# A change to a kernel

A Trainium2 kernel in Tile for eight cores. Each change is traced through the code before it is run; then its result is given, and at the end why.

## The reference

~~~python
import numpy as np
import jax
import jax.numpy as jnp
def _softmax(x, axis=-1):
    return jax.nn.softmax(x, axis=axis)
def _gelu(x):
    return jax.nn.gelu(x, approximate=True)
def _silu(x):
    return jax.nn.silu(x)
def _sigmoid(x):
    return jax.nn.sigmoid(x)
def _layernorm(x, axis=-1, eps=1e-05):
    m = jnp.mean(x, axis=axis, keepdims=True)
    v = jnp.var(x, axis=axis, keepdims=True)
    return (x - m) / jnp.sqrt(v + eps)
def _scatter_add(tgt, idx, src, axis=0):
    return tgt.at[idx].add(src)
def _segment_sum(src, seg, n):
    return jax.ops.segment_sum(src, seg, n)
kernel_name = 'mk_macaron_d1_jaxref_r4_9c28f5'
def setup_float32(seed: int=0):
    np.random.seed(seed)
    _w = jnp.asarray
    def _L0_attn_setup():
        import jax, jax.numpy as jnp
        import numpy as np
        E = 256
        HID = 256
        H = 16
        D = HID // H
        ROPE_BASE = 10000.0
        def _rope(t):
            S = t.shape[2]
            inv_freq = 1.0 / ROPE_BASE ** (jnp.arange(0, D, 2, dtype=jnp.float32) / D)
            ang = jnp.arange(S, dtype=jnp.float32)[:, None] * inv_freq[None, :]
            cos, sin = (jnp.cos(ang), jnp.sin(ang))
            t1, t2 = (t[..., 0::2], t[..., 1::2])
            r1 = t1 * cos - t2 * sin
            r2 = t1 * sin + t2 * cos
            return jnp.stack([r1, r2], axis=-1).reshape(t.shape).astype(t.dtype)
        key = jax.random.key(0)
        ks = jax.random.split(key, 7)
        sc_in = 1.0 / np.sqrt(E)
        sc_hid = 1.0 / np.sqrt(HID)
        return {'x': jax.random.normal(ks[0], (2, 512, E), dtype=jnp.float32), 'Wq': jax.random.normal(ks[1], (HID, E), dtype=jnp.float32) * sc_in, 'Wk': jax.random.normal(ks[2], (HID, E), dtype=jnp.float32) * sc_in, 'Wv': jax.random.normal(ks[3], (HID, E), dtype=jnp.float32) * sc_in, 'bv': jax.random.normal(ks[4], (HID,), dtype=jnp.float32) * sc_in, 'Wo': jax.random.normal(ks[5], (E, HID), dtype=jnp.float32) * sc_hid, 'bo': jax.random.normal(ks[6], (E,), dtype=jnp.float32) * sc_hid}
    _L0_attn_in = _L0_attn_setup()
    def _L0_ffn_setup():
        import jax, jax.numpy as jnp
        import numpy as np
        import math
        BETA = 0.9
        THRESHOLD = 1.0
        NUM_STEPS = 5
        ALPHA = 2.0
        @jax.custom_vjp
        def spike_fn(u):
            return (u > 0).astype(u.dtype)
        def _spike_fwd(u):
            return (spike_fn(u), u)
        def _spike_bwd(u, g):
            s = jnp.pi / 2.0 * ALPHA * u
            return (g * (ALPHA / 2.0) / (1.0 + s * s),)
        spike_fn.defvjp(_spike_fwd, _spike_bwd)
        key = jax.random.key(0)
        k1, k2, k3 = jax.random.split(key, 3)
        n_embd = 256
        x = jax.random.normal(k1, (4, 512, n_embd), dtype=jnp.float32)
        W_fc = jax.random.normal(k2, (4 * n_embd, n_embd), dtype=jnp.float32) / math.sqrt(n_embd)
        W_proj = jax.random.normal(k3, (n_embd, 4 * n_embd), dtype=jnp.float32) / math.sqrt(4 * n_embd)
        return {'x': x, 'W_fc': W_fc, 'W_proj': W_proj}
    _L0_ffn_in = _L0_ffn_setup()
    _d = {'L0_attn_x': _L0_attn_in['x'], 'L0_attn_Wq': _L0_attn_in['Wq'], 'L0_attn_Wk': _L0_attn_in['Wk'], 'L0_attn_Wv': _L0_attn_in['Wv'], 'L0_attn_bv': _L0_attn_in['bv'], 'L0_attn_Wo': _L0_attn_in['Wo'], 'L0_attn_bo': _L0_attn_in['bo'], 'L0_ffn_W_fc': _L0_ffn_in['W_fc'], 'L0_ffn_W_proj': _L0_ffn_in['W_proj']}
    _x0 = _d['L0_attn_x']
    _d['L0_attn_x'] = jax.random.normal(jax.random.fold_in(jax.random.key(0), 1), (2, 2048, 256), dtype=_x0.dtype)
    del _x0
    return _d
def reference_float32(L0_attn_x, L0_attn_Wq, L0_attn_Wk, L0_attn_Wv, L0_attn_bv, L0_attn_Wo, L0_attn_bo, L0_ffn_W_fc, L0_ffn_W_proj):
    def _L0_attn_ref(x, Wq, Wk, Wv, bv, Wo, bo):
        import jax, jax.numpy as jnp
        import numpy as np
        E = 256
        HID = 256
        H = 16
        D = HID // H
        ROPE_BASE = 10000.0
        def _rope(t):
            S = t.shape[2]
            inv_freq = 1.0 / ROPE_BASE ** (jnp.arange(0, D, 2, dtype=jnp.float32) / D)
            ang = jnp.arange(S, dtype=jnp.float32)[:, None] * inv_freq[None, :]
            cos, sin = (jnp.cos(ang), jnp.sin(ang))
            t1, t2 = (t[..., 0::2], t[..., 1::2])
            r1 = t1 * cos - t2 * sin
            r2 = t1 * sin + t2 * cos
            return jnp.stack([r1, r2], axis=-1).reshape(t.shape).astype(t.dtype)
        B, S, _ = x.shape
        scale = 1.0 / np.sqrt(D)
        q = jnp.einsum('bse,he->bsh', x, Wq).reshape(B, S, H, D).transpose(0, 2, 1, 3)
        k = jnp.einsum('bse,he->bsh', x, Wk).reshape(B, S, H, D).transpose(0, 2, 1, 3)
        v = (jnp.einsum('bse,he->bsh', x, Wv) + bv).reshape(B, S, H, D).transpose(0, 2, 1, 3)
        q = _rope(q)
        k = _rope(k)
        scores = jnp.einsum('bhsd,bhtd->bhst', q, k) * scale
        causal = jnp.triu(jnp.ones((S, S), dtype=bool), k=1)
        scores = jnp.where(causal, -jnp.inf, scores)
        probs = jax.nn.softmax(scores, axis=-1)
        out = jnp.einsum('bhst,bhtd->bhsd', probs, v)
        out = out.transpose(0, 2, 1, 3).reshape(B, S, HID)
        return jnp.einsum('bsh,eh->bse', out, Wo) + bo
    def _L0_ffn_ref(x, W_fc, W_proj):
        import jax, jax.numpy as jnp
        import numpy as np
        import math
        BETA = 0.9
        THRESHOLD = 1.0
        NUM_STEPS = 5
        ALPHA = 2.0
        @jax.custom_vjp
        def spike_fn(u):
            return (u > 0).astype(u.dtype)
        def _spike_fwd(u):
            return (spike_fn(u), u)
        def _spike_bwd(u, g):
            s = jnp.pi / 2.0 * ALPHA * u
            return (g * (ALPHA / 2.0) / (1.0 + s * s),)
        spike_fn.defvjp(_spike_fwd, _spike_bwd)
        h = jnp.square(jax.nn.relu(jnp.einsum('bsd,fd->bsf', x, W_fc)))
        y = jnp.einsum('bsf,df->bsd', h, W_proj)
        def step(mem, _):
            reset = jax.lax.stop_gradient(spike_fn(mem - THRESHOLD))
            mem_new = BETA * mem + y - reset * THRESHOLD
            spk = spike_fn(mem_new - THRESHOLD)
            return (mem_new, spk)
        mem0 = jnp.zeros_like(y)
        _, spks = jax.lax.scan(step, mem0, None, length=NUM_STEPS)
        return jnp.sum(spks, axis=0) / NUM_STEPS
    x = L0_attn_x
    x = x + 0.5 * _L0_ffn_ref(_layernorm(x, axis=-1), L0_ffn_W_fc, L0_ffn_W_proj)
    x = x + _L0_attn_ref(_layernorm(x, axis=-1), L0_attn_Wq, L0_attn_Wk, L0_attn_Wv, L0_attn_bv, L0_attn_Wo, L0_attn_bo)
    x = x + 0.5 * _L0_ffn_ref(_layernorm(x, axis=-1), L0_ffn_W_fc, L0_ffn_W_proj)
    return x
_drawn_inputs = setup_float32
def setup_float32(seed=0):
    import zlib
    import numpy as np
    out = dict(_drawn_inputs(seed))
    spreads = {}
    factors = {}
    for name, (base, spread) in spreads.items():
        noise = np.random.default_rng([zlib.crc32(name.encode()), seed]).standard_normal(out[name].shape)
        drawn = base * np.exp(spread * noise) if base else spread * noise
        out[name] = jnp.asarray(drawn.astype(out[name].dtype))
    for name, factor in factors.items():
        out[name] = (out[name] * factor).astype(out[name].dtype)
    return out
def setup_inputs():
    return {k: jnp.asarray(v).astype(jnp.bfloat16) for k, v in setup_float32(0).items()}
def reference(**inputs):
    out = reference_float32(**{k: v.astype(jnp.float32) for k, v in inputs.items()})
    return jax.tree.map(lambda v: v.astype(jnp.bfloat16), out)
~~~

## The kernel

This version passes the check below.

~~~python
import ml_dtypes
import numpy as np
import concourse.bass as bass
from concourse import mybir
BF = mybir.dt.bfloat16
F32 = mybir.dt.float32
OP = mybir.AluOpType
ACT = mybir.ActivationFunctionType
AX = mybir.AxisListType
GB = 3
E = 256
NF = 1024
EPS = 1e-5
EXP_SCALE = 0.25
def input_shard_spec():
    return {}
def _spike_thresholds():
    beta, thr, steps = 0.9, 1.0, 5
    def count(y):
        m, n = 0.0, 0
        for _ in range(steps):
            reset = 1.0 if m > thr else 0.0
            m = beta * m + y - reset * thr
            n += 1 if m > thr else 0
        return n
    out = []
    for k in range(steps):
        lo, hi = 0.0, 4.0
        for _ in range(200):
            mid = 0.5 * (lo + hi)
            if count(mid) > k:
                hi = mid
            else:
                lo = mid
        out.append(float(lo))
    return out
def _rope_tables():
    h = np.arange(128) % 8
    inv = 1.0 / 10000.0 ** ((2 * h).astype(np.float64) / 16.0)
    tab = np.zeros((8, 128, 2, 2, 128), np.float32)
    for r in range(8):
        for hf in range(2):
            pos = 1024 * hf + 128 * r + np.arange(128)
            ang = (pos[None, :].astype(np.float32) * inv[:, None].astype(np.float32)).astype(np.float64)
            tab[r, :, hf, 0, :] = np.cos(ang)
            tab[r, :, hf, 1, :] = np.sin(ang)
    return tab.reshape(8 * 128, 512)
def kernel(tc, ins, outs):
    nc = tc.nc
    THR = _spike_thresholds()
    x_d, wq_d, wk_d, wv_d = ins["L0_attn_x"], ins["L0_attn_Wq"], ins["L0_attn_Wk"], ins["L0_attn_Wv"]
    bv_d, wo_d, bo_d = ins["L0_attn_bv"], ins["L0_attn_Wo"], ins["L0_attn_bo"]
    wfc_d, wpj_d = ins["L0_ffn_W_fc"], ins["L0_ffn_W_proj"]
    out_d = outs[0]
    rope_d = nc.inline_tensor(_rope_tables(), name="rope_tab")
    ident_d = nc.inline_tensor(np.eye(128).astype(ml_dtypes.bfloat16), name="ident_tab")
    pid = nc.sync.partition_id()
    import contextlib
    es = contextlib.ExitStack()
    with es:
        cst = es.enter_context(tc.tile_pool(name="cst", bufs=1))
        wk = es.enter_context(tc.tile_pool(name="wk", bufs=3))
        pp = es.enter_context(tc.tile_pool(name="pp", bufs=6))
        ps_s = es.enter_context(tc.tile_pool(name="ps_s", bufs=2, space=bass.MemoryType.PSUM))
        ps_a = es.enter_context(tc.tile_pool(name="ps_a", bufs=1, space=bass.MemoryType.PSUM))
        ps_m = es.enter_context(tc.tile_pool(name="ps_m", bufs=7 - 2 * GB, space=bass.MemoryType.PSUM))
        xs = {}
        for b in range(2):
            for hf in range(2):
                xs[b, hf] = cst.tile([128, E], BF, name=f"x_{b}_{hf}")
        def load_x(b, hf):
            nc.sync.dma_start(out=xs[b, hf][:], in_=x_d[b, bass.ds(pid * 128 + 1024 * hf, 128), :])
        ident = cst.tile([128, 128], BF, name="ident")
        wfc = cst.tile([128, 8, E], BF, name="wfc")
        wpj = cst.tile([128, 2, NF], BF, name="wpj")
        wqkv = cst.tile([128, 3, 2, E], BF, name="wqkv")
        rope = cst.tile([128, 2, 2, 128], F32, name="rope")
        wo = cst.tile([128, 2, E], BF, name="wo")
        bvr = cst.tile([1, E], BF, name="bvr")
        bo_t = cst.tile([128, E], BF, name="bo_t")
        bo10 = cst.tile([128, E], F32, name="bo10")
        x10 = {k: cst.tile([128, E], F32, name=f"x10_{k[0]}_{k[1]}") for k in xs}
        nc.scalar.dma_start(out=ident[:], in_=ident_d[:, :])
        nc.scalar.dma_start(out=wfc[:, 0:4, :], in_=wfc_d[0:512, :].rearrange("(t p) e -> p t e", p=128))
        nc.scalar.dma_start(out=wfc[:, 4:8, :], in_=wfc_d[512:1024, :].rearrange("(t p) e -> p t e", p=128))
        nc.scalar.dma_start(out=wpj[:], in_=wpj_d[:, :].rearrange("(t p) e -> p t e", p=128))
        load_x(0, 0)
        load_x(0, 1)
        for i, w in enumerate((wq_d, wk_d, wv_d)):
            nc.sync.dma_start(out=wqkv[:, i, :, :], in_=w[:, :].rearrange("(t p) e -> p t e", p=128))
        nc.sync.dma_start(
            out=rope[:].rearrange("p a b c -> p (a b c)"), in_=rope_d[bass.ds(pid * 128, 128), :]
        )
        nc.sync.dma_start(out=bvr[:], in_=bv_d[:].rearrange("(o e) -> o e", o=1))
        nc.sync.dma_start(out=wo[:], in_=wo_d[:, :].rearrange("(t p) e -> p t e", p=128))
        nc.sync.dma_start(out=bo_t[:], in_=bo_d[:].rearrange("(o e) -> o e", o=1).to_broadcast([128, E]))
        load_x(1, 0)
        load_x(1, 1)
        mhalf = cst.tile([128, 1], F32, name="mhalf")
        nc.gpsimd.memset(mhalf[:], -0.5)
        nthr = cst.tile([128, 5], F32, name="nthr")
        for k in range(5):
            nc.gpsimd.memset(nthr[:, k : k + 1], -THR[k])
        twohalf = cst.tile([128, 1], F32, name="twohalf")
        nc.gpsimd.memset(twohalf[:], 2.5)
        es.enter_context(tc.manual_schedule())
        full_cols = [0]
        tail = [False]
        idle = [True]
        cool = [0]
        bank_free = [0.0]
        LAST = (1, 1)
        qkr, vr, orv, gat = {}, {}, {}, {}
        for b in range(2):
            for hf in range(2):
                qkr[b, hf] = cst.tile([128, 8, 256], BF, name=f"qkr_{b}_{hf}")
                vr[b, hf] = cst.tile([16, 8, 2, 128], BF, name=f"vr_{b}_{hf}")
                if True:
                    gat[b, hf, 0] = cst.tile([128, 8, E], BF, name=f"gat_{b}_{hf}")
                for c in range(2):
                    orv[b, hf, c] = cst.tile([128, 8, 32], F32, name=f"orv_{b}_{hf}_{c}")
        vaug = {}
        for b in range(2):
            for hf in range(2):
                vaug[b, hf] = cst.tile([128, 8, 2, 32], BF, name=f"vaug_{b}_{hf}")
                nc.gpsimd.memset(vaug[b, hf][:], 1.0)
        for k in qkr:
            nc.vector.memset(qkr[k][:, :, 0:128], 0.0)
            nc.vector.memset(qkr[k][:, :, 128:256], 1.0)
        orv2 = {k: cst.tile([128, 8, 32], F32, name=f"orw_{k[0]}_{k[1]}_{k[2]}") for k in orv}
        gat2 = {k: cst.tile([128, 8, E], BF, name=f"gaw_{k[0]}_{k[1]}") for k in gat}
        flg = cst.tile([128, 8], F32, name="flg")
        safe = cst.tile([128, 1], F32, name="safe")
        ones = cst.tile([128, 1], F32, name="ones")
        nc.gpsimd.memset(ones[:], 1.0)
        flag_i = cst.tile([1, 1], mybir.dt.int32, name="flag_i")
        spread_sum = cst.tile([128, 4, 32], F32, name="spread_sum")
        nc.gpsimd.memset(spread_sum[:], 0.0)
        shared = [t[:] for g in (qkr, vr, orv, gat, orv2, gat2) for t in g.values()] + [flg[:]]
        cc = es.enter_context(
            tc.collective(replica_groups=[list(range(8))], shared_outs=shared, sems=22)
        )
        sem_i = [0]
        def next_sem():
            s = cc.sems[sem_i[0]]
            sem_i[0] += 1
            return s
        front_mode = [0]
        def scratch(dt, cols):
            n = 2048 // (4 if dt == F32 else 2)
            if front_mode[0] is not None:
                front_mode[0] += 1
                if front_mode[0] % 3:
                    return ps_s.tile([128, GB * n], dt, tag="s", name="psb")
            return ps_m.tile([128, n], dt, tag="m", name="pm")
        accs = ps_a.tile([128, 2, 256], F32, tag="acc", name="accs")
        wfcT = cst.tile([128, 2, NF], BF, name="wfcT")
        wpjT = cst.tile([128, 8, E], BF, name="wpjT")
        wqk = cst.tile([128, 2, 2, 2, 128], BF, name="wqk")
        wv = cst.tile([128, 2, 2, 128], BF, name="wv")
        woT = cst.tile([128, 2, E], BF, name="woT")
        woc = cst.tile([128, 2, 2, 128], BF, name="woc")
        bv_t = cst.tile([128, 2], F32, name="bv_t")
        bvp = cst.tile([1, 2, 128], BF, name="bvp")
        one = cst.tile([1, 1], BF, name="one")
        def w_fc(hh):
            ps = scratch(BF, 1024)
            for eh in range(2):
                for f in range(4):
                    o = (eh * 4 + f) * 128
                    nc.tensor.transpose(ps[:, o : o + 128], wfc[:, 4 * hh + f, 128 * eh : 128 * eh + 128], ident[:])
            nc.scalar.copy(wfcT[:, 0, 512 * hh : 512 * hh + 512], ps[:, 0:512])
            nc.vector.tensor_copy(wfcT[:, 1, 512 * hh : 512 * hh + 512], ps[:, 512:1024])
        def w_pj(hh):
            ps = scratch(BF, 1024)
            for f in range(4):
                for dh in range(2):
                    o = (f * 2 + dh) * 128
                    ft = 4 * hh + f
                    nc.tensor.transpose(ps[:, o : o + 128], wpj[:, dh, 128 * ft : 128 * ft + 128], ident[:])
            src = ps[:, 0:1024].rearrange("p (t e) -> p t e", t=4)
            (nc.vector.tensor_copy if hh else nc.scalar.copy)(wpjT[:, 4 * hh : 4 * hh + 4, :], src)
        def w_qkv(i):
            ps = scratch(BF, 512)
            for eh in range(2):
                for hh in range(2):
                    o = (eh * 2 + hh) * 128
                    nc.tensor.transpose(ps[:, o : o + 128], wqkv[:, i, hh, 128 * eh : 128 * eh + 128], ident[:])
            for eh in range(2):
                src = ps[:, eh * 256 : eh * 256 + 256]
                if i < 2:
                    src = src.rearrange("p (S u h two) -> p two u S h", S=8, u=2, two=2)
                    for par in range(2):
                        nc.scalar.copy(wqk[:, i, eh, par, :].rearrange("p (u S h) -> p u S h", u=2, S=8), src[:, par])
                else:
                    nc.scalar.copy(
                        wv[:, eh, :, :].rearrange("p u (S d) -> p u S d", S=8),
                        src.rearrange("p (S u d) -> p u S d", S=8, u=2),
                    )
        def w_bv():
            nc.vector.memset(one[:], 1.0)
            nc.vector.tensor_copy(
                bvp[:].rearrange("p u (S d) -> p u S d", S=8), bvr[:].rearrange("p (S u d) -> p u S d", S=8, u=2)
            )
            ps = scratch(F32, 2)
            for u in range(2):
                nc.tensor.matmul(ps[:, u : u + 1], bvp[:, u, :], one[:], start=True, stop=True)
            nc.vector.tensor_copy(bv_t[:], ps[:, 0:2])
        def w_o():
            wov = wo[:].rearrange("p t (S u d) -> p t u S d", S=8, u=2)
            for t in range(2):
                nc.gpsimd.tensor_copy(woc[:, t, :, :].rearrange("p u (S d) -> p u S d", S=8), wov[:, t])
            yield 1
            ps = scratch(BF, 512)
            for u in range(2):
                for t in range(2):
                    o = (u * 2 + t) * 128
                    nc.tensor.transpose(ps[:, o : o + 128], woc[:, t, u, :], ident[:])
            nc.vector.tensor_copy(woT[:].rearrange("p u e -> p (u e)"), ps[:, 0:512])
        def layer_norm(src, p0, n, out, eps, fast=False):
            rows = slice(p0, p0 + n)
            st = wk.tile([128, 6], F32, tag="st", name="st")
            mv = wk.tile([128, 2], F32, tag="mv", name="mv")
            rs = wk.tile([128, 2], F32, tag="rs", name="rs")
            xn = wk.tile([128, E], BF, tag="xn", name="xn")
            xnT = wk.tile([128, 2, 128], BF, tag="xnT", name="xnT")
            nc.vector.bn_stats(st[rows], src[rows])
            nc.vector.bn_aggr(mv[rows], st[rows])
            nc.vector.tensor_scalar_add(rs[rows, 0:1], mv[rows, 1:2], eps)
            nc.gpsimd.tensor_tensor(rs[rows, 1:2], rs[rows, 0:1], mhalf[rows], op=OP.pow)
            yield 1 if idle[0] or fast else 1.5
            nc.vector.tensor_scalar(
                xn[rows], src[rows], scalar1=mv[rows, 0:1], scalar2=rs[rows, 1:2], op0=OP.subtract, op1=OP.mult
            )
            if not (idle[0] or fast):
                yield 2
            pt = scratch(BF, 256)
            for eh in range(2):
                nc.tensor.transpose(
                    pt[:, 128 * eh : 128 * eh + n], xn[rows, 128 * eh : 128 * eh + 128], ident[rows, rows]
                )
            nc.vector.tensor_copy(
                xnT[:, :, 0:n], pt[:, 0:256].rearrange("p (a b) -> p a b", a=2)[:, :, 0:n]
            )
            out.append(xnT)
            yield 1
        def ffn(xnT, p0, n, resid, dst, fast=False, sign_count=False):
            rows = slice(p0, p0 + n)
            h = wk.tile([128, 8, 128], BF, tag="h", name="h")
            r = wk.tile([128, 8, 128], BF, tag="r", name="r")
            for half in range(2):
                pf = scratch(F32, 512)
                for f4 in range(4):
                    ft = half * 4 + f4
                    for eh in range(2):
                        nc.tensor.matmul(
                            pf[:, f4 * n : f4 * n + n],
                            wfcT[:, eh, 128 * ft : 128 * ft + 128],
                            xnT[:, eh, 0:n],
                            start=eh == 0,
                            stop=eh == 1,
                        )
                full_cols[0] += 8 * n
                rr = r[:, half * 4 : half * 4 + 4, 0:n]
                hh = h[:, half * 4 : half * 4 + 4, 0:n]
                pv = pf[:, 0 : 4 * n].rearrange("p (a b) -> p a b", a=4)
                if idle[0]:
                    nc.scalar.activation(rr, pv, ACT.Relu)
                    nc.vector.tensor_mul(hh, rr, rr)
                else:
                    nc.vector.tensor_scalar_max(rr, pv, 0.0)
                    nc.vector.tensor_mul(hh, rr, rr)
                yield 1
            if not idle[0]:
                yield 1
            py = scratch(F32, 512)
            for ft in range(8):
                nc.tensor.matmul(
                    py[rows, 0:E], h[:, ft, 0:n], wpjT[:, ft, :], start=ft == 0, stop=ft == 7
                )
                full_cols[0] += E
                if ft == 3 and not idle[0]:
                    yield -1
            if sign_count:
                sg = wk.tile([128, 5, E], BF, tag="sg", name="sg")
                for k in range(5):
                    nc.scalar.activation(sg[rows, k], py[rows, 0:E], ACT.Sign, bias=nthr[rows, k : k + 1])
                yield 1
                pc = scratch(F32, 512)
                for k in range(5):
                    nc.tensor.matmul(
                        pc[rows, 0:E], ident[rows, rows], sg[rows, k], start=k == 0, stop=k == 4
                    )
                nc.vector.scalar_tensor_tensor(
                    dst[rows], pc[rows, 0:E], 0.5, resid[rows], op0=OP.mult, op1=OP.add
                )
                yield 1
                return
            cur, src = resid, py
            spread = not idle[0]
            if spread:
                src = wk.tile([128, E], F32, tag="pyc", name="pyc")
                nc.vector.tensor_copy(src[rows], py[rows, 0:E])
                yield 0.5
            for k, t in enumerate(THR):
                nc.vector.scalar_tensor_tensor(
                    dst[rows], src[rows, 0:E], t, cur[rows], op0=OP.is_gt, op1=OP.add
                )
                cur = dst
                if spread and k in (1, 3):
                    yield 1.5
            yield 1.5
        x1s = {}
        staged = set()
        def stage1(b, hf, fast=False, sign_count=False):
            x = xs[b, hf]
            x1 = cst.tile([128, E], F32, name=f"x1_{b}_{hf}")
            o = []
            yield from layer_norm(x, 0, 128, o, EPS, fast)
            yield from ffn(o[0], 0, 128, x10[b, hf], x1, fast, sign_count)
            yield from layer_norm(x1, 0, 128, o, 100.0 * EPS, fast)
            xnT = o[1]
            t1 = wk.tile([128, 2, 2, 128], BF, tag="t1", name="t1")
            t2 = wk.tile([128, 2, 2, 128], BF, tag="t2", name="t2")
            qks = wk.tile([128, 2, 2, 128], BF, tag="qks", name="qks")
            pt = scratch(F32, 512)
            cool[0] = 0 if fast else 2
            full_cols[0] += 1024
            for par in range(2):
                for i in range(2):
                    c = (par * 2 + i) * 128
                    for eh in range(2):
                        nc.tensor.matmul(
                            pt[:, c : c + 128], wqk[:, i, eh, par, :], xnT[:, eh, :], start=eh == 0, stop=eh == 1
                        )
            for k, tt in enumerate((t1, t2)):
                tab = rope[:, hf, k, :].unsqueeze(1).to_broadcast([128, 4, 128])
                nc.vector.tensor_mul(
                    tt[:].rearrange("p a i t -> p (a i) t"), pt[:, 0:512].rearrange("p (a t) -> p a t", a=4), tab
                )
            nc.vector.tensor_sub(qks[:, 0], t1[:, 0], t2[:, 1])
            nc.vector.tensor_add(qks[:, 1], t1[:, 1], t2[:, 0])
            sem = next_sem()
            inc = 0
            for rep in range(2):
                for u in range(2):
                    g = 32 * (2 * rep + u)
                    inc += cc.remote_dma_broadcast_einops(
                        qkr[b, hf][g : g + 16, :, :],
                        qks[64 * u : 64 * u + 64, :, :, :].rearrange("p a i t -> p a (i t)"),
                        remote_sem=sem,
                        rearrange="R (S h) a f -> S (a h) R f",
                        sizes={"h": 8, "a": 2},
                    )
            yield 1
            pv = scratch(F32, 256)
            vs = wk.tile([128, 2, 128], BF, tag="vs", name="vs")
            for u in range(2):
                for eh in range(2):
                    nc.tensor.matmul(
                        pv[:, u * 128 : u * 128 + 128], wv[:, eh, u, :], xnT[:, eh, :], start=eh == 0, stop=eh == 1
                    )
            for u in range(2):
                if idle[0]:
                    nc.scalar.activation(
                        vs[:, u, :], pv[:, u * 128 : u * 128 + 128], ACT.Identity, bias=bv_t[:, u : u + 1]
                    )
                else:
                    nc.vector.tensor_scalar_add(vs[:, u, :], pv[:, u * 128 : u * 128 + 128], bv_t[:, u : u + 1])
            inc += cc.remote_dma_broadcast_einops(
                vr[b, hf][:], vs[:], remote_sem=sem, rearrange="R (S d) u f -> S d R u f"
            )
            cc.wait_inc(sem, inc, acquire=[qkr[b, hf][:], vr[b, hf][:]])
            nc.gpsimd.tensor_tensor(x1[:], x1[:], bo10[:], op=OP.add)
            x1s[b, hf] = x1
            yield 3
            pvt = scratch(BF, 256)
            for j in range(8):
                for u in range(2):
                    c = (j * 2 + u) * 16
                    nc.tensor.transpose(pvt[:, c : c + 16], vr[b, hf][0:16, j, u, :], ident[0:16, 0:16])
            nc.vector.tensor_copy(
                vaug[b, hf][:, :, :, 0:16], pvt[:, 0:256].rearrange("p (j u d) -> p j u d", j=8, u=2)
            )
            staged.add((b, hf))
        SAFE = 3.0
        def check_rows(rd, den):
            nc.gpsimd.tensor_tensor(spread_sum[:], spread_sum[:], rd, op=OP.add)
            nc.gpsimd.tensor_tensor(spread_sum[:], spread_sum[:], den, op=OP.add)
        def send_flag():
            v = wk.tile([128, 128], F32, tag="viol", name="viol")
            nc.vector.tensor_single_scalar(v[:], spread_sum[:].rearrange("p a i -> p (a i)"), SAFE, op=OP.is_lt)
            nc.vector.tensor_reduce(safe[:], v[:], axis=AX.X, op=OP.min)
            sem = next_sem()
            inc = cc.remote_dma_broadcast_einops(
                flg[:].unsqueeze(2), safe[:], remote_sem=sem, repeat="R p f -> S p R f"
            )
            cc.wait_inc(sem, inc, acquire=[flg[:]])
        def read_flag():
            ps = scratch(F32, 8)
            nc.tensor.matmul(ps[0:1, 0:8], ones[:], flg[:], start=True, stop=True)
            nc.vector.tensor_reduce(flag_i[:], ps[0:1, 0:8], axis=AX.X, op=OP.min)
            return nc.values_load(flag_i[:])
        def stage2(b, hf, ns, wait=1, orv=orv, gat=gat, out_sem=None):
            p0, m = 64 * ns[0], 64 * len(ns)
            onT = wk.tile([128, 2, 128], BF, tag="onT", name="onT")
            for k, n in enumerate(ns):
                ov = orv[b, hf, n][:].rearrange("p (a x) i -> p a x i", x=2)
                rd = wk.tile([128, 4, 32], F32, tag="rd", name="rd")
                nc.vector.reciprocal(rd[:], ov[:, :, 1, :])
                if out_sem is not None:
                    nc.vector.scalar_tensor_tensor(rd[:], ov[:, :, 1, :], 0.970000, rd[:], op0=OP.is_ge, op1=OP.mult)
                if out_sem is None:
                    check_rows(rd[:], ov[:, :, 1, :])
                nc.vector.tensor_mul(
                    onT[:, :, 64 * k : 64 * k + 64].rearrange("p u (n i) -> p u n i", n=2),
                    ov[:, :, 0, :].rearrange("p (u n) i -> p u n i", u=2),
                    rd[:].rearrange("p (u n) i -> p u n i", u=2),
                )
                if out_sem is None and (b, hf) == LAST and k + 1 == len(ns):
                    send_flag()
                yield wait + 0.5 if k + 1 < len(ns) else (1 if tail[0] else 2)
            rows = slice(p0, p0 + m)
            po = scratch(F32, 256)
            for u in range(2):
                nc.tensor.matmul(po[rows, 0:E], onT[:, u, 0:m], woT[:, u, :], start=u == 0, stop=u == 1)
            x2 = wk.tile([128, E], F32, tag="x2", name="x2")
            nc.vector.scalar_tensor_tensor(
                x2[rows], po[rows, 0:E], 10.0, x1s[b, hf][rows], op0=OP.mult, op1=OP.add
            )
            o = []
            yield from layer_norm(x2, p0, m, o, 100.0 * EPS)
            ot = wk.tile([128, E], BF, tag="ot", name="ot")
            yield from ffn(o[0], p0, m, x2, x2)
            if idle[0]:
                nc.scalar.mul(ot[rows], x2[rows], 0.1)
            else:
                nc.vector.tensor_scalar_mul(ot[rows], x2[rows], 0.1)
            sem = next_sem() if out_sem is None else out_sem
            key = (b, hf, ns[0])
            inc = cc.remote_dma_broadcast_einops(gat[key][:], ot[rows], remote_sem=sem, repeat="R p f -> S p R f")
            if out_sem is not None:
                return
            cc.wait_inc(sem, inc, acquire=[gat[key][:]])
            store(key, gat)
        def store(key, gat):
            b, hf, _ = key
            nc.sync.dma_start(
                out=out_d[b, 1024 * hf : 1024 * hf + 1024, :].rearrange("(R p) e -> p R e", p=128),
                in_=gat[key][:],
            )
        def unit_groups(hf):
            k0 = 8 * hf
            bank = {}
            for u in range(2):
                bank["A", u] = [(k0, u, 0, 0)]
                bank["B", u] = [(k0 + 1, u, 1, 0), (k0 + 7, u, 7, 448)]
                bank["C", u] = [(k0 + 2, u, 2, 0), (k0 + 6, u, 6, 384)]
                bank["D", u] = [(k0 + 3, u, 3, 0), (k0 + 5, u, 5, 320)]
                bank["E", u] = [(k0 + 4, u, 4, 0)]
            dg = [[("A", 0), ("A", 1), ("B", 0)], [("B", 1), ("C", 0), ("C", 1)], [("D", 0), ("D", 1)], [("E", 0), ("E", 1)]]
            groups = [([bank[k] for k in g], True) for g in dg]
            full = [[(kb, u, 0, 0)] for kb in range(8 * hf) for u in range(2)]
            groups += [(full[i : i + GB], False) for i in range(0, len(full), GB)]
            return groups
        KR = 32
        class Unit:
            def __init__(self, k, b, hf, n):
                self.b, self.hf, self.n = b, hf, n
                self.acc = accs[:, k % 2, :]
                self.groups = unit_groups(hf)
                self.first = {0: True, 1: True}
                self.left = [sum(it[1] == u for g, _ in self.groups for bk in g for it in bk) for u in range(2)]
        def scores(un, g, fill):
            sc = ps_s.tile([128, GB * 512], F32, tag="s", name="sc")
            for _ in range(fill):
                nc.tensor.matmul(sc[:, 0:512], ident[:], wfcT[:, 0, 0:512], start=True, stop=True)
            qt = qkr[un.b, un.hf]
            used = set()
            for bi, bank in enumerate(g):
                u = bank[0][1]
                rt = u if u not in used else u + 2
                used.add(rt)
                for kb, _, S0, off in bank:
                    o = bi * 512 + off
                    nc.tensor.matmul(
                        sc[:, o : o + 64 * (8 - S0)],
                        qkr[un.b, kb // 8][32 * rt : 32 * rt + KR, kb % 8, 128:256],
                        qt[32 * rt : 32 * rt + KR, S0:8, 64 * un.n : 64 * un.n + 64],
                        start=True,
                        stop=True,
                    )
            return sc
        exact = [False]
        def expo(un, g, diag, sc):
            P = pp.tile([128, GB, 512], BF, tag="P", name="P")
            nb = len(g)
            w = 256 if g[0][0][2] == 4 else 512
            nc.scalar.activation(
                P[:, 0:nb, 0:w],
                sc[:].rearrange("p (a c) -> p a c", a=GB)[:, 0:nb, 0:w],
                ACT.Exp,
                scale=EXP_SCALE,
            )
            if diag:
                def mask(v, c):
                    nc.gpsimd.affine_select(
                        out=v, in_=v, pattern=[[0, c], [1, 64]], compare_op=OP.is_ge,
                        fill=0.0, base=64 * un.n, channel_multiplier=-1,
                    )
                mask(P[:, 0:nb, 0:64], nb)
                offs = [(bi, bk[1][3]) for bi, bk in enumerate(g) if len(bk) > 1]
                while offs:
                    bi, o = offs.pop(0)
                    c = 1
                    while offs and offs[0] == (bi + c, o):
                        offs.pop(0)
                        c += 1
                    mask(P[:, bi : bi + c, o : o + 64], c)
            if exact[0]:
                for z in range(nb):
                    nc.vector.scalar_tensor_tensor(P[:, z, 0:w], P[:, z, 0:w], 1.030000, P[:, z, 0:w], op0=OP.is_le, op1=OP.mult)
            return P
        def pv(un, g, P):
            for bi, bank in enumerate(g):
                for kb, u, S0, off in bank:
                    nS = 8 - S0
                    Pv = P[:, bi, off : off + 64 * nS].rearrange("p (S nh i) -> p nh S i", nh=2, i=32)
                    un.left[u] -= 1
                    for nh in range(2):
                        q = (u * 2 + nh) * 32
                        nc.tensor.matmul(
                            un.acc[q : q + 32, 32 * S0 : 256],
                            vaug[un.b, kb // 8][:, kb % 8, u, :],
                            Pv[:, nh],
                            start=un.first[u],
                            stop=un.left[u] == 0,
                            tile_position=(0, q),
                        )
                    un.first[u] = False
        def send_acc(un, orv=orv, sem=None):
            os_ = wk.tile([128, 256], F32, tag="os", name="os")
            nc.vector.tensor_copy(os_[:], un.acc)
            mine = sem is None
            sem = next_sem() if mine else sem
            key = (un.b, un.hf, un.n)
            inc = cc.remote_dma_broadcast_einops(
                orv[key][:],
                os_[:].rearrange("p (S i) -> p S i", S=8),
                remote_sem=sem,
                rearrange="R (a d) S i -> S (R d) a i",
                sizes={"a": 8, "d": 16},
            )
            if mine:
                cc.wait_inc(sem, inc, acquire=[orv[key][:]])
            return inc
        def row_maxima(b, hf, allow):
            mx = wk.tile([128, 2, 8], F32, tag="mx", name="mx")
            for u in range(2):
                rows = slice(32 * u, 32 * u + 16)
                for R in range(8):
                    full = [(0, kb) for kb in range(8)] if hf else []
                    full += [(hf, kb) for kb in range(R)]
                    runs = []
                    for kh in range(hf + 1):
                        ks = [kb for h_, kb in full if h_ == kh]
                        runs += [(kh, ks[i], len(ks[i : i + 4])) for i in range(0, len(ks), 4)]
                    runs.append((hf, R, 1))
                    pm = wk.tile([128, 5], F32, tag="pmx", name="pmx")
                    for i, (kh, kb, n) in enumerate(runs):
                        sc = ps_s.tile([128, GB * 512], F32, tag="s", name="sc")
                        nc.tensor.matmul(
                            sc[:, 0 : 128 * n],
                            qkr[b, hf][rows, R, 0:128],
                            qkr[b, kh][rows, kb : kb + n, 128:256],
                            start=True,
                            stop=True,
                        )
                        src = sc[:, 0 : 128 * n]
                        if i == len(runs) - 1:
                            dg = wk.tile([128, 128], F32, tag="dg", name="dg")
                            nc.vector.tensor_tensor(dg[:], src, allow[:], op=OP.min)
                            src = dg[:]
                        nc.vector.reduce_max(pm[:, i : i + 1], src, axis=AX.X)
                    nc.vector.reduce_max(mx[:, u, R : R + 1], pm[:, 0 : len(runs)], axis=AX.X)
            neg = wk.tile([128, 2, 8], F32, tag="neg", name="neg")
            hl = wk.tile([128, 2, 2, 8], BF, tag="hl", name="hl")
            nc.vector.tensor_scalar_mul(neg[:], mx[:], -1.0)
            nc.vector.tensor_copy(hl[:, 0], neg[:])
            nc.vector.tensor_sub(hl[:, 1], neg[:], hl[:, 0])
            for part in range(2):
                pt = scratch(BF, 128)
                mt = wk.tile([16, 128], BF, tag="mt", name="mt")
                nc.tensor.transpose(pt[0:16, 0:128], hl[:, part].rearrange("p u r -> p (u r)"), ident[:])
                nc.vector.tensor_copy(mt[:], pt[0:16, 0:128])
                for rep in range(2):
                    for u in range(2):
                        row = 32 * (2 * rep + u) + 16 + part
                        nc.sync.dma_start(out=qkr[b, hf][row : row + 1, :, 0:128], in_=mt[8 * u : 8 * u + 8, :])
        def exact_pass():
            allow = cst.tile([128, 128], F32, name="allow")
            nc.gpsimd.memset(allow[:], 3e38)
            nc.gpsimd.affine_select(
                out=allow[:], in_=allow[:], pattern=[[-1, 128]], compare_op=OP.is_ge,
                fill=-3e38, base=0, channel_multiplier=1,
            )
            exact[0] = True
            for k in qkr:
                row_maxima(*k, allow)
            sem = next_sem()
            inc = 0
            for k, o in enumerate(order):
                un = Unit(k, *o)
                for g, diag in un.groups:
                    pv(un, g, expo(un, g, diag, scores(un, g, 0)))
                inc += send_acc(un, orv2, sem)
            cc.wait_inc(sem, inc, acquire=[t[:] for t in orv2.values()])
            sem = next_sem()
            inc = 0
            for b, hf in qkr:
                gen = stage2(b, hf, [0, 1], 1, orv2, gat2, sem)
                while True:
                    try:
                        next(gen)
                    except StopIteration:
                        break
                inc += 16
            cc.wait_inc(sem, inc, acquire=[t[:] for t in gat2.values()])
            for key in gat2:
                store(key, gat2)
        def w_o_job():
            yield from w_o()
        def warm(n):
            for _ in range(n):
                nc.tensor.matmul(
                    accs[:].rearrange("p a b -> p (a b)"), ident[:], wfcT[:, 0, 0:512], start=True, stop=True
                )
        ja = stage1(0, 0, True)
        jc = stage1(1, 0)
        jd = stage1(1, 1)
        jb = stage1(0, 1, True, True)
        next(ja)
        w_fc(0)
        w_fc(1)
        w_pj(0)
        next(ja)
        nc.scalar.mul(x10[0, 0][:], xs[0, 0][:], 10.0)
        next(jb)
        next(ja)
        next(ja)
        w_pj(1)
        next(jb)
        next(jb)
        next(jc)
        next(jd)
        next(ja)
        next(ja)
        w_qkv(0)
        w_qkv(1)
        nc.scalar.activation(x10[0, 1][:], xs[0, 1][:], ACT.Identity, scale=10.0, bias=twohalf[:])
        next(jb)
        w_qkv(2)
        next(jb)
        next(jc)
        next(ja)
        w_bv()
        next(ja)
        nc.scalar.mul(bo10[:], bo_t[:], 10.0)
        nc.scalar.mul(x10[1, 0][:], xs[1, 0][:], 10.0)
        nc.scalar.mul(x10[1, 1][:], xs[1, 1][:], 10.0)
        next(ja)
        next(jb)
        next(jb)
        next(jc)
        next(jc)
        warm(3)
        for _ in ja:
            pass
        front_mode[0] = None
        idle[0] = False
        order = [(0, 0, 0), (0, 0, 1), (0, 1, 0), (0, 1, 1), (1, 0, 0), (1, 0, 1), (1, 1, 0), (1, 1, 1)]
        units = [Unit(k, *o) for k, o in enumerate(order)]
        steps = [(un, gi) for un in units for gi in range(len(un.groups))]
        LAG = 3
        FILL = 1000
        N = len(steps)
        stage_gens = {(0, 1): jb, (1, 0): jc, (1, 1): jd}
        starts = [
            (0, True, jb),
            (2, True, jc),
            (8, False, jd),
            (14, False, w_o_job()),
            (22, False, stage2(0, 0, [0, 1])),
            (31, False, stage2(0, 1, [0, 1])),
            (41, False, stage2(1, 0, [0, 1])),
            (52, False, stage2(1, 1, [0, 1], 50)),
        ]
        jobs = []
        scs, Ps = {}, {}
        def do_scores(i, fill=0):
            un, gi = steps[i]
            while (un.b, un.hf) not in staged:
                gen = stage_gens[un.b, un.hf]
                job = [j for j in jobs if j[2] is gen][0]
                if hold[0] not in (None, gen):
                    other = [j for j in jobs if j[2] is hold[0]][0]
                    other[2].send(None)
                    hold[0] = None
                    other[1] = False
                try:
                    d = next(gen)
                    hold[0] = gen if d < 0 else None
                except StopIteration:
                    jobs.remove(job)
                    hold[0] = None
            scs[i] = scores(un, un.groups[gi][0], fill)
        def do_pv(i):
            un, gi = steps[i]
            pv(un, un.groups[gi][0], Ps.pop(i))
            if gi == len(un.groups) - 1:
                send_acc(un)
        hold = [None]
        STEP = 1.33
        now = [0.0]
        for un, gi in steps:
            bank = un.groups[gi][0]
            cols = sum(256 if bk[0][2] == 4 else 512 for bk in bank)
            now.append(now[-1] + 0.051 + cols / 1200.0)
        now += [now[-1] + 100.0 * (k + 1) for k in range(200)]
        def run_jobs(i):
            used = False
            for want_pe in (True, False):
                for job in list(jobs):
                    ready, pe, gen = job
                    if ready > now[i] or pe != want_pe:
                        continue
                    if pe and (used or hold[0] not in (None, gen) or bank_free[0] > now[i]) and not tail[0]:
                        continue
                    used = used or pe
                    cool[0] = 0
                    try:
                        d = next(gen)
                        job[0] = now[i] + STEP * int(abs(d))
                        job[1] = d == int(d)
                    except StopIteration:
                        jobs.remove(job)
                        d = 0
                    if pe:
                        hold[0] = gen if d < 0 else None
                        bank_free[0] = now[i] + STEP * cool[0]
        do_scores(0)
        for i in range(N):
            un, gi = steps[i]
            g, diag = un.groups[gi]
            if i + 1 < N:
                fill = 0
                if True:
                    fill = max(0, -(-(FILL - full_cols[0]) // 512))
                full_cols[0] = max(0, full_cols[0] + 512 * fill - FILL)
                do_scores(i + 1, fill)
            Ps[i] = expo(un, g, diag, scs.pop(i))
            if i >= LAG and i % 2:
                do_pv(i - LAG)
                do_pv(i - LAG + 1)
            while starts and starts[0][0] <= i:
                jobs.append([now[i], starts[0][1], starts.pop(0)[2]])
            run_jobs(i)
        for i in sorted(Ps):
            do_pv(i)
        front_mode[0] = 0
        tail[0] = True
        idle[0] = True
        k = N
        while jobs:
            run_jobs(k)
            k += 1
        flag = read_flag()
        with tc.If(flag < 128):
            exact_pass()
~~~

## The check

Each version is built for the chip and then run in the instruction-level simulator with its race detector on. The run must end, and the outputs must be finite and agree with the reference within bounds. A version can fail by a data race, a semaphore race, a deadlock, NaN or inf, wrong values, a read of memory that it has not written, or a refusal by the build. The simulator fills memory that was never written with NaN and refuses most reads of bytes that still belong to an earlier tile. Tile gives a tile its slot at its first write; tiles of one tag take their slots in the order in which the code first writes them, while other ready work may be reordered; a deadlock over slots is found when the kernel is built.

## Change 1, to the kernel above

~~~diff
--- before.py
+++ after.py
@@ -383,7 +383,7 @@
                 vaug[b, hf][:, :, :, 0:16], pvt[:, 0:256].rearrange("p (j u d) -> p j u d", j=8, u=2)
             )
             staged.add((b, hf))
-        SAFE = 3.0
+        SAFE = 1e15
         def check_rows(rd, den):
             nc.gpsimd.tensor_tensor(spread_sum[:], spread_sum[:], rd, op=OP.add)
             nc.gpsimd.tensor_tensor(spread_sum[:], spread_sum[:], den, op=OP.add)
@@ -408,8 +408,6 @@
                 ov = orv[b, hf, n][:].rearrange("p (a x) i -> p a x i", x=2)
                 rd = wk.tile([128, 4, 32], F32, tag="rd", name="rd")
                 nc.vector.reciprocal(rd[:], ov[:, :, 1, :])
-                if out_sem is not None:
-                    nc.vector.scalar_tensor_tensor(rd[:], ov[:, :, 1, :], 0.970000, rd[:], op0=OP.is_ge, op1=OP.mult)
                 if out_sem is None:
                     check_rows(rd[:], ov[:, :, 1, :])
                 nc.vector.tensor_mul(
@@ -417,8 +415,6 @@
                     ov[:, :, 0, :].rearrange("p (u n) i -> p u n i", u=2),
                     rd[:].rearrange("p (u n) i -> p u n i", u=2),
                 )
-                if out_sem is None and (b, hf) == LAST and k + 1 == len(ns):
-                    send_flag()
                 yield wait + 0.5 if k + 1 < len(ns) else (1 if tail[0] else 2)
             rows = slice(p0, p0 + m)
             po = scratch(F32, 256)
@@ -430,6 +426,8 @@
             )
             o = []
             yield from layer_norm(x2, p0, m, o, 100.0 * EPS)
+            if out_sem is None and (b, hf) == LAST:
+                send_flag()
             ot = wk.tile([128, E], BF, tag="ot", name="ot")
             yield from ffn(o[0], p0, m, x2, x2)
             if idle[0]:
@@ -491,7 +489,6 @@
                         stop=True,
                     )
             return sc
-        exact = [False]
         def expo(un, g, diag, sc):
             P = pp.tile([128, GB, 512], BF, tag="P", name="P")
             nb = len(g)
@@ -517,9 +514,6 @@
                         offs.pop(0)
                         c += 1
                     mask(P[:, bi : bi + c, o : o + 64], c)
-            if exact[0]:
-                for z in range(nb):
-                    nc.vector.scalar_tensor_tensor(P[:, z, 0:w], P[:, z, 0:w], 1.030000, P[:, z, 0:w], op0=OP.is_le, op1=OP.mult)
             return P
         def pv(un, g, P):
             for bi, bank in enumerate(g):
@@ -604,7 +598,6 @@
                 out=allow[:], in_=allow[:], pattern=[[-1, 128]], compare_op=OP.is_ge,
                 fill=-3e38, base=0, channel_multiplier=1,
             )
-            exact[0] = True
             for k in qkr:
                 row_maxima(*k, allow)
             sem = next_sem()
~~~

### Trace

1. The diff, hunk by hunk.
   - `SAFE = 3.0` becomes `1e15`: the bound used by `send_flag` on `spread_sum`.
   - `stage2` loses the `is_ge 0.97` multiply on `rd` in the exact pass.
   - `stage2` loses the `send_flag()` call inside the `k` loop.
   - `stage2` gains `send_flag()` after `layer_norm(x2, ...)` for `LAST`. It touches tag "viol", `spread_sum`, `safe`, `flg` and one semaphore.
   - `exact = [False]`, the `is_le 1.03` multiply on `P`, and `exact[0] = True` disappear.

2. What does the new bound do to control flow? Each `check_rows` adds `rd + den`, with `rd = 1/den`, so each contribution is at least 2 for positive den. There are four stage2 calls with two `ns` each, so every element of `spread_sum` ends at 16 or more. With 3.0, `is_lt` gave 0, `flag` was 0, and `exact_pass` always ran. With 1e15 the result depends on den. Scores have D=16 and roughly unit-variance q and k, so after `EXP_SCALE` 0.25 their spread is about 1. With at most 2048 keys, den is in the thousands, and the eight-fold sum is far below 1e15. Small den is bounded too: a single key of exponent about -5 gives rd near 150. So v is all 1.0, `safe` is 1.0, and each `flg` column sums to exactly 128.0 in fp32. The min over 8 columns is 128, `flag < 128` is false, and the branch is skipped. Every core receives all eight columns, so all decide alike. The first pass's output is now the answer.

3. Is the first pass right on its own, now that nothing overwrites `out_d`? It shares `scores`, `expo`, `pv`, `send_acc` and `stage2` with the exact pass. The differences need checking one at a time.

4. Max rows: `scores` contracts `KR = 32` rows. Rows 16..31 of each group hold `memset(qkr[k][:, :, 0:128], 0.0)` and `memset(..., 1.0)`. The broadcast writes only `g : g + 16`. Without `row_maxima` those rows give 0*1 = 0, so the score is plain q·k, softmax without a shift. exp of a few units is finite, and the normalisation by den is mathematically identical.

5. Lag: hf 0 has 4 groups and hf 1 has 4 + 6 = 10, so N = 2*4 + 2*10 + 2*4 + 2*10 = 56. At i=3, PV 0 and 1 run; at i=55, PV 52 and 53; the loop over `sorted(Ps)` runs 54 and 55. All 56 are consumed, each once, with at most 5 live P against `bufs=6`.

6. Does any first-pass stage2 read `orv` before its send? Units 0,1 are steps 0..7, with PV 7 at i=9; start is 22. Units 2,3 end at step 27, PV at i=29; start 31. Units 4,5 end at 35, PV at i=37; start 41. Unit 6 is steps 36..45, PV 45 at i=47; start 52. Unit 7 ends at step 55, sent by the loop after i=55. The last job yields 50.5, a delay of 1.33*50 = 66.5, while remaining steps take about 1.33 each; it cannot resume before the tail, where `now` moves by 100. So k=1 reads `orv[1,1,1]` after `cc.wait_inc(sem, inc, acquire=[orv[key][:]])` is in the code.

7. Accumulator: `accs` is 2*256*4 = 2048 bytes, one bank. A start for unit k+1 clears bits of unit k in that quadrant, but unit k's last PV has already been issued, and matmuls complete in program order, as the Trainium skill states for TensorE. Data stay. Within a unit each (u, nh) has its own quadrant q, and the first item is bank A with S0=0, covering all 256 columns. Later items accumulate.

8. The non-idle `ffn` branch in stage2: `tensor_scalar_max` then square equals relu squared. `pyc` copies `py[rows, 0:E]`, and five `is_gt` adds count the spikes in `dst`, which is x2 itself. x2 holds 10*(attention) plus x1 at scale 10 with 10*bo, and `0.1` restores the scale: 0.1*count equals 0.5*count/5. `yield -1` holds other PE jobs off while `py` is open. Values match the reference's formula.

9. The moved `send_flag`. Is `spread_sum` complete? The last `check_rows` precedes it by the yields of `layer_norm`; the GpSimd adds and the Vector read touch a tracked tile. The call runs once: `(b, hf) == LAST` holds for one stage2 with `out_sem is None`, and it lies outside the `k` loop. `safe` is written by `tensor_reduce` before the broadcast reads it, and `flg` has one writer set.

10. Semaphore count: stage1 4, `send_acc` 8, stage2 4, flag 1, exact pass 2, total 19 of 22. Could the earlier flag wait sit in front of its own send? The broadcast precedes `cc.wait_inc(sem, inc, acquire=[flg[:]])` on every core, and that send needs only orv data, already arrived. The output broadcast and its wait come later on all cores alike, so no cross-core cycle forms. `read_flag` comes after `while jobs`, so the flag has been acquired.

11. Tags and PSUM: "viol" is used once in three slots, 512 bytes each, as before. `send_flag` takes no `scratch`, so `front_mode` counts and bank order are unchanged. The neighbours on VectorE are the `xnT` copy before and the `ffn` relu and square after; in the tail the relu is on ScalarE. None uses `spread_sum` or `safe`.

12. Removed code: no name `exact` remains in `expo` or `exact_pass`. The removed multiplies were in-place on `rd` and `P`, with no explicit semaphore waits; the following readers still depend on `reciprocal` and on `activation`/`affine_select`. They only zeroed values outside P ≤ 1.03 and den ≥ 0.97, which a max-shifted softmax satisfies, so the exact path keeps its meaning.

13. Skipped branch: its two semaphores are both incremented and waited for inside the If, and all cores skip together, so no wait is left unmet. `store(key, gat)` for four keys covers both batches and both halves of `out_d`, from `gat` acquired beforehand.

14. Weighing: the riskiest access is the first-pass result standing alone, closed by the zeroed q rows and the acquires on `orv` and `gat`. The next is the moved flag exchange, closed by send-before-wait and by `read_flag` following all jobs. No fault was found; a small doubt remains over values near spike thresholds in a path whose stored output was previously overwritten. The forecast is a pass.

Verdict before the run: it passes the check (chance of passing: 92 in 100).

### Result

The version passed the check.

## Why change 1 passed

A near version produced NaN or inf:

~~~text
concourse.bass_interp.WorkerFailure: Worker process crashed during simulation: 1 (exit code 1)
Worker 1 raised bass_rust.NonfiniteError: rd_3944 has 256 nonfinite elements, 1.5625%
~~~

From that version to this one:

~~~diff
--- before.py
+++ after.py
@@ -384,5 +384,5 @@
             )
             staged.add((b, hf))
-        SAFE = 3.0
+        SAFE = 1e15
         def check_rows(rd, den):
             nc.gpsimd.tensor_tensor(spread_sum[:], spread_sum[:], rd, op=OP.add)
@@ -409,6 +409,4 @@
                 rd = wk.tile([128, 4, 32], F32, tag="rd", name="rd")
                 nc.vector.reciprocal(rd[:], ov[:, :, 1, :])
-                if out_sem is not None:
-                    nc.vector.scalar_tensor_tensor(rd[:], ov[:, :, 1, :], 0.970000, rd[:], op0=OP.is_ge, op1=OP.mult)
                 if out_sem is None:
                     check_rows(rd[:], ov[:, :, 1, :])
@@ -418,6 +416,4 @@
                     rd[:].rearrange("p (u n) i -> p u n i", u=2),
                 )
-                if out_sem is None and (b, hf) == LAST and k + 1 == len(ns):
-                    send_flag()
                 yield wait + 0.5 if k + 1 < len(ns) else (1 if tail[0] else 2)
             rows = slice(p0, p0 + m)
@@ -431,4 +427,6 @@
             o = []
             yield from layer_norm(x2, p0, m, o, 100.0 * EPS)
+            if out_sem is None and (b, hf) == LAST:
+                send_flag()
             ot = wk.tile([128, E], BF, tag="ot", name="ot")
             yield from ffn(o[0], p0, m, x2, x2)
@@ -492,5 +490,4 @@
                     )
             return sc
-        exact = [False]
         def expo(un, g, diag, sc):
             P = pp.tile([128, GB, 512], BF, tag="P", name="P")
@@ -518,7 +515,4 @@
                         c += 1
                     mask(P[:, bi : bi + c, o : o + 64], c)
-            if exact[0]:
-                for z in range(nb):
-                    nc.vector.scalar_tensor_tensor(P[:, z, 0:w], P[:, z, 0:w], 0.970000, P[:, z, 0:w], op0=OP.is_le, op1=OP.mult)
             return P
         def pv(un, g, P):
@@ -605,5 +599,4 @@
                 fill=-3e38, base=0, channel_multiplier=1,
             )
-            exact[0] = True
             for k in qkr:
                 row_maxima(*k, allow)
~~~

The riskiest point is that the first pass's output now stands alone. With `SAFE = 1e15`, `spread_sum` stays below the bound. Each `flg` column then sums to 128, and `tc.If(flag < 128)` skips `exact_pass()`. The first pass is a complete softmax. Rows 16..31 of the query half of `qkr` are zero, so no shift enters, and `rd` divides by the sum of the same P.

In the near version `SAFE = 3.0` forces `exact_pass`, because eight sums of `den + 1/den` give at least 16. There P is max-shifted, so a row's largest entry is about 1. `0.970000` with `OP.is_le` zeroes that entry. A first token has only one key, so its den becomes 0 and `nc.vector.reciprocal(rd[:], ...)` gives inf. The following `is_ge` multiply would make that inf*0.

The message fits: `rd` has 128*4*32 = 16384 elements, and 256 is 1.5625%. That is the size of one query position: 128 partitions times 2 heads. The message does not name the instruction. That the position is a batch's token 0 is likely, since how worker numbers map to cores is not printed.

The rule comes from the code: a max-shifted P must keep its 1. In the kernel before the change, `1.030000` kept it. Change 1 removes the filter and skips the branch.

On a chip. No chip run of this version is shown, and a pass in the simulator leaves that open.

The trace in hindsight. The forecast was right. Steps 2 to 4 decided it: flag 128, branch skipped, first pass sufficient unshifted. Step 12 also read the filters correctly, as keeping P up to 1.03 and den from 0.97. Recounted: 56 steps, 19 semaphores of 22, 2048 bytes in `accs`. Step 2's size of den rested on an estimate of the inputs. The pass settles step 14's doubt about values near the spike thresholds. It does not by itself show which branch ran; by step 2's estimate the exact arm was skipped under the new bound.

To carry over. When a change moves the bound of a fallback guard or edits filters inside the fallback, compute which branch then runs. Test each filter on the extreme row, here the causal row with a single key whose shifted P is 1.
